# A change to a kernel

A Trainium2 kernel in raw Bass. Each change is traced through the code before it is run; then its result is given, and at the end why.

## The inputs

The reference program's inputs, by name, type and shape:

~~~text
L0_attn_x: float32 [8, 512, 512]
L0_attn_w_attn: float32 [512, 1536]
L0_attn_b_attn: float32 [1536]
L0_attn_w_proj: float32 [512, 512]
L0_attn_b_proj: float32 [512]
L0_ffn_w_fc: float32 [2048, 512]
L0_ffn_w_proj: float32 [512, 2048]
~~~

## The kernel

This version passes the check below. Parts that the changes do not touch are left out, as marked.

~~~python
import numpy as np
from contextlib import ExitStack
import concourse.bass as bass
from concourse import mybir
BATCHES, T, E, HEADS = 8, 512, 512, 16
HD = E // HEADS
F = 4 * E
PARTS = 128
TB = T // PARTS
EC = E // PARTS
FC = F // PARTS
VW = 2 * HD + 1
THETA = 10000.0
W_UP = 16.0
S_UP = W_UP * W_UP
# ... lines 16 to 18 left out
ATTN_SCALE = float(E) ** -0.5
PROJ_K = ATTN_SCALE / S_UP
P_UP = 1.0 / (PROJ_K * BIAS_UP)
EPS_LN, EPS_BIT = 1e-5, 1e-6
NEG = -1.0e30
# ... lines 24 to 38 stand in the diff
    for u in range(FC):
        uses += [("up", u)] if prev else []
# ... lines 41 to 54 left out
N_SETUP = len(general_plan(False, True, True, True))
# ... lines 56 to 61 stand in the diff
    if isinstance(j, int) and j == BATCHES:
        return N_FIRST + N_SETUP + N_USUAL * (BATCHES - 2) + N_NO_NEXT
# ... lines 64 to 68 left out
def need(eng, semaphore, count):
    if not isinstance(count, int) or count > 0:
        eng.wait_ge(semaphore, count)
def build(nc, x, w_attn, b_attn, w_proj, b_proj, w_fc, w_down, rope, out):
# ... lines 73 to 76 left out
    HI, LO = 0, 1
    x_v = x.rearrange("(r p) e -> p r e", p=PARTS)
    out_v = out.rearrange("(r p) e -> r p e", p=PARTS)
    with ExitStack() as ctx:
        def sb(name, shape, dt):
            return ctx.enter_context(nc.sbuf_tensor(name, shape, dt))
        def sem(name):
            return ctx.enter_context(nc.semaphore(name))
# ... lines 85 to 88 left out
        c_sum = sb("c_sum", [PARTS, E], f32)
# ... lines 90 to 100 left out
        mhalf = sb("mhalf", [PARTS, TB], f32)
        qk = sb("qk", [PARTS, 2, HEADS, T], f16)
# ... lines 103 to 107 left out
        xo = sb("xo", [PARTS, TB, E], f32)
# ... lines 109 to 115 stand in the diff
        r_sum = sb("r_sum", [PARTS, TB], f32)
        mx = sb("mx", [PARTS, PARTS], f32)
        m_f = sb("m_f", [HEADS * TB, PARTS], f32)
        m_half = sb("m_half", [HEADS * TB, 2, PARTS], f16)
        bn = sb("bn", [PARTS, 4, TB, 6], f32)
# ... lines 121 to 124 left out
        shift = sb("shift", [PARTS, 4, TB], f32)
        h_negm = sb("h_negm", [PARTS, TB], f32)
# ... lines 127 to 132 stand in the diff
        theta = sb("theta", [PARTS, 2, 2], f32)
        g_sq = sb("g_sq", [PARTS, 2], f32)
        c_fin = sb("c_fin", [PARTS, 1], f32)
        LX, LP, L1, LF = range(4)
# ... lines 137 to 146 left out
        rot2 = temp[:, 2048:4096].rearrange("p (r n) -> p r n", r=2)
# ... lines 148 to 154 stand in the diff
        score = [ctx.enter_context(nc.psum_tensor(f"score{i}", [PARTS, 512], f32)) for i in range(3)]
# ... lines 156 to 158 left out
        SQ_STEPS = 3 * FC
        H_SUM, H_SQ = 264, 268
        x_in, xres_in = sem("x_in"), sem("xres_in")
        wv_in, wp_in, rope_in, rows_in = sem("wv_in"), sem("wp_in"), sem("rope_in"), sem("rows_in")
        wqk_in = [sem(f"wqk_in{c}") for c in range(EC)]
        wfc_in, wdown_in = ([sem(f"{n}{i}") for i in range(PIECES)] for n in ("wfc_in", "wdown_in"))
        stacked = [sem(f"stacked{g}") for g in range(4)]
        shift_rows = sem("shift_rows")
        stored = sem("stored")
        consts, rows_zero, ident_copy, k_rows = (
            sem(n) for n in ("consts", "rows_zero", "ident_copy", "k_rows"))
        wv_hi, wp_hi, rot_cross, rot_step, rot_done, wqk_hi = (
            sem(n) for n in ("wv_hi", "wp_hi", "rot_cross", "rot_step", "rot_done", "wqk_hi"))
        w_low, w_ready, bias_step, bias_cols = (sem(n) for n in ("w_low", "w_ready", "bias_step", "bias_cols"))
        g_sums, g_step, g_total, tern_half, tern_ready, sign_full, sign_drained = (
            sem(n) for n in ("g_sums", "g_step", "g_total", "tern_half", "tern_ready", "sign_full", "sign_drained"))
        c_full, c_ready = sem("c_full"), sem("c_ready")
        g_full, g_drained = sem("g_full"), sem("g_drained")
        s_full, s_drained = sem("s_full"), sem("s_drained")
        pv_full, pv_drained = sem("pv_full"), sem("pv_drained")
        down_full, down_drained = sem("down_full"), sem("down_drained")
# ... lines 180 to 185 stand in the diff
            sem(n) for n in ("m_neg", "m_hi", "o_sums", "o_recip", "o_ready", "x1_ready"))
        bn_done = [sem(f"bn_done{i}") for i in range(4)]
        mv_done = [sem(f"mv_done{i}") for i in range(4)]
        ln_terms = [sem(f"ln_terms{i}") for i in range(4)]
        h_step, h_terms = sem("h_step"), sem("h_terms")
        ln_pow = [sem(f"ln_pow{i}") for i in range(4)]
        ln_ready = [sem(f"ln_ready{i}") for i in range(4)]
        sq_step, out_ready = sem("sq_step"), sem("out_ready")
# ... lines 194 to 214 left out
        def _(sp):
# ... lines 216 to 225 left out
            sp.dma_start(b_row, b_attn[:, 0:2 * E]).then_inc(rows_in, 16)
            sp.dma_start(x1[:, :, :], w_proj.rearrange("(c p) n -> p c n", p=PARTS)).then_inc(wp_in, 16)
            sp.wait_ge(w_low, 2 + EC)
# ... lines 229 to 233 left out
            sp.wait_ge(w_ready, 2)
            sp.dma_start(qk[96:98, 1, :, :], t16[96:98, 0, :].unsqueeze(1).to_broadcast([2, HEADS, T])
# ... lines 236 to 266 stand in the diff
                        src = qkn[HD * i:HD * (i + 1), g % 2, :, :]
                        head = qk[:, :, 4 * g + i, :]
# ... lines 269 to 276 stand in the diff
                            sp.wait_ge(down_full, TB * j)
                        if setup:
                            sp.wait_ge(tern_ready, 2 * FC)
                        row = TB * j if isinstance(j, int) else sp.snap(TB * j)
                        sp.dma_start(xres, x_v[:, bass.ds(row, TB), :]).then_inc(xres_in, 16)
# ... lines 282 to 291 stand in the diff
        def _(pe):
            pe.wait_ge(consts, CONSTS)
            pe.wait_ge(ident_copy, 3)
# ... lines 295 to 300 left out
            def gamma_total(m):
                pe.wait_ge(g_step, 5 * m + 1)
                if m:
                    pe.wait_ge(sign_drained, FC)
                nc.tensor.matmul(down[:, m:m + 1], ones32[:, :], gt[:, m:m + 1], start=True, stop=True
                                 ).then_inc(g_total, 1)
            def sign_turn(n):
# ... lines 308 to 312 left out
                                             t16[:, n % 2, PARTS * c:PARTS * (c + 1)], ident16[:, :])
# ... lines 314 to 328 stand in the diff
                    return mm
# ... lines 330 to 338 left out
                def hidden_sums(u):
                    drained("up", u)
                    for half in (HI, LO):
                        for tb in range(TB):
                            first, final = u == 0 and half == HI, u == FC - 1 and half == LO
                            mm = nc.tensor.matmul(pv[:, H_SUM + tb:H_SUM + tb + 1],
                                                  hT[:, half, u, PARTS * tb:PARTS * (tb + 1)], ones16[:, 0:1],
                                                  start=first and tb == 0, stop=final, skip_group_check=True)
# ... lines 347 to 353 stand in the diff
                    mm.then_inc(hsq_full, 1)
                def ffn_down(tb, part):
                    if part == 0:
                        need(pe, down_drained, TB * (j - 1) + tb)
                    for u in range(4 * part, 4 * part + 4):
                        for half in (HI, LO):
                            mm = nc.tensor.matmul(down[:, :], hT[:, half, u, PARTS * tb:PARTS * (tb + 1)], t2T[:, u, :],
# ... lines 361 to 371 stand in the diff
                            mm = nc.tensor.matmul(bank[:, at:at + n], qk[0:96, 0, u, PARTS * tb:PARTS * (tb + 1)],
                                                  qk[0:96, 1, u, 0:n], start=(at == 0), stop=True,
                                                  skip_group_check=True)
                            at += n
                        mm.then_inc(s_full, 1)
                def scores(h):
                    def part(bank, at, s, t0, t1, start):
                        return nc.tensor.matmul(bank[:, at:at + t1 - t0], qk[0:98, 1, h, PARTS * s:PARTS * (s + 1)],
                                                qk[0:98, 0, h, t0:t1], start=start, stop=True, skip_group_check=True)
# ... lines 381 to 402 stand in the diff
                            for half in (HI, LO):
# ... lines 404 to 407 left out
                    mm.then_inc(pv_full, 1)
                def x_turn(tb):
                    pe.wait_ge(xn_ready, TB * (j + 1) + tb + 1)
                    bank = claim("xT", tb)
                    turn(bank, lambda c: xn[:, tb % 2, PARTS * c:PARTS * (c + 1)]).then_inc(g_full, 1)
# ... lines 413 to 441 left out
                def x2_turn(tb):
                    pe.wait_ge(xn2_ready, TB * j + tb + 1)
                    bank = claim("x2T", tb)
                    turn(bank, lambda c: xn[:, tb % 2, PARTS * c:PARTS * (c + 1)]).then_inc(g_full, 1)
# ... lines 446 to 467 stand in the diff
                    hidden_sums(FC - 2)
                    hidden_sums(FC - 1)
                if here:
                    scores(0)
# ... lines 472 to 477 stand in the diff
                        values(tb)
                    bias_columns()
                    pe.wait_ge(w_low, 2 + EC)
                for h in range(HEADS):
                    if nxt and h in QK_AT:
                        queries_keys(*QK_AT[h])
                    if setup and h == W2_FROM - 1:
# ... lines 485 to 533 stand in the diff
                    for u in range(FC):
                        mm = nc.tensor.matmul(down[:, :], ones16[:, :], t2T[:, u, :], start=(u == 0), stop=(u == FC - 1))
# ... lines 536 to 538 left out
        def _(act):
            def high(out, in_, bias=None, scale=1.0):
                if bias is None:
                    return nc.scalar.activation(out, in_, ACT.Copy, scale=scale)
# ... lines 543 to 548 stand in the diff
                    return gen[general_bank(j, k)]
                def blocks(bank, n=PARTS):
                    return bank[:, :].rearrange("p (c t) -> p c t", t=n)
# ... lines 552 to 558 stand in the diff
                def x_turned(tb):
                    high(xT[:, HI, :, PARTS * tb:PARTS * (tb + 1)], blocks(filled("xT", tb))).then_inc(xT_hi, 1)
                def values(tb):
                    bank = filled("v", tb)
                    if here and tb == 0:
                        act.wait_ge(pv_full, HEADS * (j + 1))
                    high(v_sb[:, tb, :, 0:HD], blocks(bank, HD)).then_inc(v_hi, 1)
                def queries_keys(g, which):
# ... lines 567 to 569 left out
                    if which == 0:
                        need(act, stacked[(g - 2) % 4], 192 * (j + 1 + (1 if g >= 2 else 0)))
                    high(qkn[:, g % 2, 1 + which, :], bank[:, :], bias=qk_bias[:, EC * which + g:EC * which + g + 1]
# ... lines 573 to 586 stand in the diff
                def copy_y(tb):
# ... lines 588 to 590 left out
                def residual(tb):
                    if tb == 0:
                        act.wait_ge(xres_in, 16 * (j + 1))
                    act.wait_ge(ln_ready[LP], TB * j + tb + 1)
# ... lines 595 to 600 stand in the diff
                def x2_turned(tb):
                    high(x2T[:, HI, :, PARTS * tb:PARTS * (tb + 1)], blocks(filled("x2T", tb))).then_inc(x2T_hi, 1)
# ... lines 603 to 623 left out
                for u in range(FC):
                    if prev:
# ... lines 626 to 636 stand in the diff
                                     ).then_inc(wv_hi, 1)
                        x_turned(X_AT[u])
# ... lines 639 to 642 left out
                if nxt and not here:
                    for c in range(EC):
                        act.wait_ge(rot_done, c + 1)
                        high(wa[:, HI, c, 0:2 * E], rot1[:, c % 2, :], scale=W_UP).then_inc(wqk_hi, 1)
# ... lines 647 to 693 left out
        def _(dve):
# ... lines 695 to 730 left out
            def biases():
                dve.wait_ge(bias_step, 3)
                dve.wait_ge(rot_cross, 2 * EC + 2)
                V.tensor_tensor(b_r1, b_r1, b_r2, ALU.add).then_inc(bias_step, 1)
                dve.wait_ge(bias_cols, 1)
                V.tensor_scalar(qk_bias[:, :], down[:, 0:2 * EC], W_UP, None, ALU.mult).then_inc(w_ready, 1)
            def projection_weights():
                dve.wait_ge(wp_hi, 1)
                for c in range(EC):
                    last_op = V.scalar_tensor_tensor(out=wp[:, LO, c, :], in0=x1[:, c, :], scalar=W_UP,
                                                     in1=wp[:, HI, c, :], op0=ALU.mult, op1=ALU.subtract)
# ... lines 742 to 747 stand in the diff
                    return bank[:, :].rearrange("p (c t) -> p c t", t=n)
                def thresholds(m):
# ... lines 750 to 753 left out
                    s0 = 1 + 5 * m
# ... lines 755 to 763 left out
                    if m == 1:
# ... lines 765 to 767 left out
                        dve.wait_ge(g_step, s0 + 6)
# ... lines 769 to 775 left out
                                           op1=ALU.subtract).then_inc(tern_ready, 1)
# ... lines 777 to 783 stand in the diff
                            n = PARTS * (tb + 1)
                            part = score[i][:, at:at + n]
                            op = V.tensor_tensor_reduce(part, part, mask_rows[:, T - n:T], 1.0, -3.0e38, ALU.add,
                                                        ALU.max, mx[:, TB * u + tb:TB * u + tb + 1])
                            at += n
                        op.then_inc(s_drained, 1)
                def halve_maxima():
                    bank = bank_of("shift", 0)
                    dve.wait_ge(g_full, g0 + G["shift", 0] + 1)
                    V.tensor_scalar(m_f[:, :], bank[0:HEADS * TB, 0:PARTS], -1.0 / ROW_UP, P_LIFT * S_UP / ROW_UP,
                                    ALU.mult, ALU.add).then_inc(m_neg, 1)
                    dve.wait_ge(m_neg, j + 1)
                    V.tensor_copy(m_half[:, HI, :], m_f[:, :]).then_inc(m_hi, 1)
                    dve.wait_ge(m_hi, j + 1)
                    low(m_half[:, LO, :], m_f[:, :], m_half[:, HI, :]).then_inc(g_drained, 1)
                def moments(ln, tb):
# ... lines 800 to 823 stand in the diff
                    V.scalar_tensor_tensor(out=h_var[:, :], in0=pv[:, H_SQ:H_SQ + TB], scalar=1.0 / F,
                                           in1=h_msq[:, :], op0=ALU.mult, op1=ALU.subtract).then_inc(h_step, 1)
                    dve.wait_ge(h_step, 3 * (j - 1) + 3)
                    V.tensor_scalar(e_fin[:, :], h_var[:, :], EPS_BIT, c_fin[:, 0:1], ALU.add, ALU.mult
                                    ).then_inc(h_terms, 1)
# ... lines 829 to 839 stand in the diff
                    n = TB * (j - 1) + tb
                    if tb == 0:
                        dve.wait_ge(h_terms, j)
                    dve.wait_ge(mv_done[LF], n + 1)
                    V.tensor_tensor(veps[:, LF, tb:tb + 1], mv[:, LF, tb, 1:2], e_fin[:, tb:tb + 1], ALU.add
                                    ).then_inc(ln_terms[LF], 1)
# ... lines 846 to 855 left out
                    V.scalar_tensor_tensor(out=qkn[:, g % 2, 3 * which, :], in0=bank_of("qk", (g, which))[:, :],
                                           scalar=qk_bias[:, EC * which + g:EC * which + g + 1],
                                           in1=qkn[:, g % 2, 1 + which, :], op0=ALU.add, op1=ALU.subtract
                                           ).then_inc(g_drained, 1)
# ... lines 860 to 879 left out
                def o_low(tb):
                    dve.wait_ge(oT_hi, TB * j + tb + 1)
                    low(oT[:, tb % 2, LO, :, :], blocks(bank_of("oT", tb)), oT[:, tb % 2, HI, :, :]
                        ).then_inc(g_drained, 1)
                def y_moments(tb):
                    n = TB * j + tb
                    dve.wait_ge(y_copied, n + 1)
                    V.bn_stats(bn[:, LP, tb, :], bank_of("proj", tb)[:, :]).then_inc(g_drained, 1)
# ... lines 888 to 894 stand in the diff
                    V.scalar_tensor_tensor(out=x1[:, tb, :], in0=y_sb[:, tb % 2, :], scalar=rstd[:, LP, tb:tb + 1],
                                           in1=xres[:, tb, :], op0=ALU.mult, op1=ALU.add).then_inc(x1_ready, 1)
                    dve.wait_ge(x1_ready, n + 1)
                    V.bn_stats(bn[:, L1, tb, :], x1[:, tb, :]).then_inc(bn_done[L1], 1)
# ... lines 899 to 911 stand in the diff
                    ternary(0)
# ... lines 913 to 927 stand in the diff
                    if nxt and u in X_AT:
                        x_low(X_AT[u])
                    if setup and u + 2 < FC:
# ... lines 931 to 937 stand in the diff
                    value_weights()
# ... lines 939 to 951 left out
                for h in range(HEADS):
                    if nxt and h in QK_AT:
                        qk_low(*QK_AT[h])
                    if setup and h == W2_FROM - 1:
# ... lines 956 to 968 stand in the diff
                    for u in w2_chunks(setup, h):
                        if u + 2 < FC:
                            ternary(FC + u + 2)
# ... lines 972 to 1025 stand in the diff
            run(dve, iteration)
        @block.gpsimd
        def _(pool):
            P = nc.gpsimd
# ... lines 1030 to 1052 left out
            def crossed(out, w, n):
# ... lines 1054 to 1056 left out
                for k in range(2):
                    sin = s2[:, :, k].unsqueeze(1).to_broadcast([n, 2, E // 2])
                    P.tensor_tensor(o2[:, :, :, k], w2[:, :, :, 1 - k], sin, ALU.mult).then_inc(rot_cross, 1)
            def crossed_weights():
# ... lines 1061 to 1065 left out
                    crossed(rot2[:, c % 2, :], wa_in[:, c, 0:2 * E], PARTS)
                pool.wait_ge(rows_in, 80)
# ... lines 1068 to 1073 stand in the diff
                    P.tensor_tensor(rstd[:, ln, tbs], veps[:, ln, tbs], mhalf[:, 0:width], ALU.pow
                                    ).then_inc(ln_pow[ln], 1)
                    pool.wait_ge(ln_pow[ln], n)
                    P.tensor_tensor(shift[:, ln, tbs], negm[:, ln, tbs], rstd[:, ln, tbs], ALU.mult
                                    ).then_inc(ln_ready[ln], 1)
                def power1(ln, b, tb):
# ... lines 1080 to 1085 stand in the diff
                        pool.wait_ge(sq_step, n)
                    whole = acc_add if u else acc
                    P.tensor_tensor(whole[:, :], hT[:, HI, u, :], hT[:, LO, u, :], ALU.add).then_inc(sq_step, 1)
                    pool.wait_ge(sq_step, n + 1)
                    P.tensor_tensor(whole[:, :], whole[:, :], whole[:, :], ALU.mult).then_inc(sq_step, 1 if u else 2)
                    if u:
                        pool.wait_ge(sq_step, n + 2)
                        P.tensor_tensor(acc[:, :], acc[:, :], acc_add[:, :], ALU.add).then_inc(sq_step, 1)
# ... lines 1094 to 1100 left out
                                    ALU.is_lt).then_inc(tern_half, 1)
# ... lines 1102 to 1114 stand in the diff
                if setup:
# ... lines 1116 to 1156 left out
~~~

## The check

Each version is built for the chip and then run in the instruction-level simulator with its race detector on. The run must end, and the outputs must be finite and agree with the reference within bounds. A version can fail by a data race, a semaphore race, a deadlock, NaN or inf, wrong values, a read of memory that it has not written, or a refusal by the build. The simulator fills memory that was never written with NaN and refuses most reads of bytes that still belong to an earlier tile.

## Change 1, to the kernel above

~~~diff
--- before.py
+++ after.py
@@ -24,15 +24,17 @@
 QK_AT = {1: (0, 0), 2: (0, 1), 3: (1, 0), 4: (1, 1), 7: (2, 0), 8: (2, 1), 11: (3, 0), 12: (3, 1)}
 DOWN_AT = {0: [(1, 0)], 5: [(1, 1), (1, 2)], 6: [(1, 3)], 9: [(2, 0), (2, 1)], 10: [(2, 2), (2, 3)],
            13: [(3, 0), (3, 1)], 14: [(3, 2), (3, 3)]}
-FINAL_AT = {8: 1, 12: 2, 15: 3}
+FINAL_AT = {7: 1, 11: 2, 15: 3}
 SQUARES_AT = 6
-FINISH_AT = {6: 0, 9: 1, 13: 2}
+FINISH_AT = {6: 0, 8: 1, 12: 2}
 W2_FROM = 5
-EARLY = 7
-MAX_AT = {0: 7, 1: 8, 3: 9, 4: 10, 6: 11, 7: 12, 9: 13, 10: 14, 12: 15}
-SHIFT_AT = 14
-X_AT = {8: 0, 10: 1, 12: 2, 14: 3}
-X_NORM_AT = 4
+STEP_MAX = {9: 0, 10: 1, 13: 2, 14: 3}
+LATE_MAX = (4, 5, 6)
+EARLY = len(STEP_MAX) + len(LATE_MAX)
+MAX_AT = {0: 7, 2: 8, 4: 9, 6: 10, 8: 11, 9: 12, 10: 13, 11: 14, 12: 15}
+SHIFT_AT = 13
+X_AT = {7: 0, 9: 1, 11: 2, 14: 3}
+X_NORM_AT = 5
 CONSTS = 13
 def general_plan(prev, here, nxt, setup):
     uses = []
@@ -56,6 +58,18 @@
 N_USUAL = len(general_plan(True, True, True, False))
 N_NO_NEXT = len(general_plan(True, True, False, False))
 AFTER_O = N_USUAL - 1 - general_plan(True, True, True, False)["oT", 3]
+def score_plan(here, nxt):
+    uses = [("max", h) for h in range(EARLY, HEADS)] + [("scores", 0)] if here else []
+    for h in range(HEADS):
+        if nxt and here and h in STEP_MAX:
+            uses.append(("next max", STEP_MAX[h]))
+        if here and h + 1 < HEADS:
+            uses.append(("scores", h + 1))
+    if nxt:
+        uses += [("next max", h) for h in (LATE_MAX if here else range(EARLY))]
+    return {use: 3 * k for k, use in enumerate(uses)}
+def score_base(j):
+    return 0 if isinstance(j, int) and j < 0 else 6 * HEADS * j + 3 * EARLY
 def general_base(j):
     if isinstance(j, int) and j <= 0:
         return 0 if j < 0 else N_FIRST
@@ -109,7 +123,6 @@
         xn = sb("xn", [PARTS, 2, E], f32)
         x1 = sb("x1", [PARTS, TB, E], f32)
         probs = sb("probs", [PARTS, 2, 2, 1280], f16)
-        z = sb("z", [PARTS, E], f32)
         acc = sb("acc", [PARTS, T], f32)
         acc_add = sb("acc_add", [PARTS, T], f32)
         oA = sb("oA", [PARTS, TB, HD], f32)
@@ -127,6 +140,7 @@
         h_msq = sb("h_msq", [PARTS, TB], f32)
         h_var = sb("h_var", [PARTS, TB], f32)
         e_fin = sb("e_fin", [PARTS, TB], f32)
+        spare = sb("spare", [PARTS, 1], f32)
         gs = sb("gs", [PARTS, 2 * EC], f32)
         gt = sb("gt", [PARTS, 2], f32)
         gam = sb("gam", [PARTS, 2], f32)
@@ -148,7 +162,7 @@
         b_row, b_r1, b_r2 = (temp[0:1, 4096 + 1024 * i:5120 + 1024 * i] for i in range(3))
         vb_in, pb_in = temp[:, 7168:7680], temp[:, 7680:8192]
         rope_sb = probs[:, 0, :, :].rearrange("p a n -> p (a n)").bitcast(f32)[:, 0:2 * E]
-        m_stage = z[:, 0:PARTS]
+        m_stage = acc[:, 0:PARTS]
         t16 = acc_add[:, :].bitcast(f16).rearrange("p (r e) -> p r e", r=2)
         below = acc[:, :].bitcast(f16).rearrange("p (r e) -> p r e", r=2)
         x2T_junk = x2T[:, 0, :, :].rearrange("p c t -> p (c t)")
@@ -180,6 +194,7 @@
         hsum_full, hsq_full = sem("hsum_full"), sem("hsq_full")
         xn_ready, xT_hi, v_hi, qk_hi, h_full, exp_full = (
             sem(n) for n in ("xn_ready", "xT_hi", "v_hi", "qk_hi", "h_full", "exp_full"))
+        gelu_done = sem("gelu_done")
         oT_hi, y_copied, xb_ready, xn2_ready, x2T_hi, fin_ready = (
             sem(n) for n in ("oT_hi", "y_copied", "xb_ready", "xn2_ready", "x2T_hi", "fin_ready"))
         m_neg, m_hi, o_sums, o_recip, o_ready, x1_ready = (
@@ -236,31 +251,32 @@
                          ).then_inc(k_rows, 16)
             def iteration(j, prev, here, nxt, setup):
                 G, g0 = general_plan(prev, here, nxt, setup), general_base(j)
+                S, s0 = score_plan(here, nxt), score_base(j)
                 if nxt and here:
                     row = TB * (j + 1) if isinstance(j, int) else sp.snap(TB * (j + 1))
                     need(sp, xn_ready, TB * (j + 1))
                     if not setup:
                         sp.wait_ge(g_full, g0 - AFTER_O)
                     sp.dma_start(xo[:, :, :], x_v[:, bass.ds(row, TB), :]).then_inc(x_in, 16)
+                if here:
+                    sp.wait_ge(g_drained, g0 + G["shift", 0] + 1)
+                    for half in (HI, LO):
+                        sp.dma_start(qk[96 + half:97 + half, 0, :, :].rearrange("o h (b t) -> o (h b) t", b=TB),
+                                     m_half[:, half, :]).then_inc(shift_rows, 16)
                 if setup:
                     sp.wait_ge(tern_ready, FC)
                     for i in range(PIECES):
                         sp.dma_start(stage[:, len_piece * i:len_piece * (i + 1)], w_down[PARTS * i:PARTS * (i + 1), :]
                                      ).then_inc(wdown_in[i], 16)
-                if here:
-                    sp.wait_ge(g_drained, g0 + G["shift", 0] + 1)
-                    for half in (HI, LO):
-                        sp.dma_start(qk[96 + half:97 + half, 0, :, :].rearrange("o h (b t) -> o (h b) t", b=TB),
-                                     m_half[:, half, :]).then_inc(shift_rows, 16)
                 def store(tb):
                     row = TB * (j - 1) + tb if isinstance(j, int) else sp.snap(TB * (j - 1) + tb)
                     sp.wait_ge(out_ready, TB * (j - 1) + tb + 1)
-                    sp.dma_start(out_v[bass.ds(row, 1), :, :].rearrange("r p e -> p (r e)"), z[:, :]
+                    sp.dma_start(out_v[bass.ds(row, 1), :, :].rearrange("r p e -> p (r e)"), xn[:, tb % 2, :]
                                  ).then_inc(stored, 16)
                 def stack(g):
                     if here:
                         n = max(4 * g + 3, max(h for h, what in QK_AT.items() if what[0] == g) + 2)
-                        sp.wait_ge(s_full, 96 * j + 48 + 3 * n + 3)
+                        sp.wait_ge(s_full, s0 + S["scores", n] + 3)
                     else:
                         sp.wait_ge(g_drained, g0 + G["qk", (g, 1)] + 1)
                     for i in range(4):
@@ -269,8 +285,6 @@
                         sp.dma_start(head[0:32, :, :], src[:, 1:3, :]).then_inc(stacked[g], 16)
                         sp.dma_start(head[32:64, :, :], src[:, 0:3:2, :]).then_inc(stacked[g], 16)
                         sp.dma_start(head[64:96, :, :], src[:, 1:4:2, :]).then_inc(stacked[g], 16)
-                if prev:
-                    store(0)
                 for g in range(4):
                     if g == 3 and here:
                         if prev:
@@ -282,10 +296,8 @@
                     if nxt:
                         stack(g)
                     if prev:
-                        if g in (0, 1):
-                            store(g + 1)
-                        if g == 3:
-                            store(3)
+                        for tb in ((), (0, 1), (2,), (3,))[g]:
+                            store(tb)
             run(sp, iteration)
             sp.wait_ge(stored, 16 * TB * BATCHES)
         @block.tensor
@@ -314,15 +326,16 @@
                 mm.then_inc(sign_full, 1)
             def iteration(j, prev, here, nxt, setup):
                 G, g0 = general_plan(prev, here, nxt, setup), general_base(j)
+                S, s0 = score_plan(here, nxt), score_base(j)
                 def claim(name, n):
                     k = G[name, n]
                     need(pe, g_drained, g0 + k - 2)
                     return gen[general_bank(j, k)]
                 def drained(name, n):
                     pe.wait_ge(g_drained, g0 + G[name, n] + 1)
-                def claim_score(k):
-                    need(pe, s_drained, 96 * j + k - 2)
-                    return score[k % 3]
+                def claim_score(use, i):
+                    need(pe, s_drained, s0 + S[use] + i - 2)
+                    return score[i]
                 def turn(bank, block, n=EC):
                     for c in range(n):
                         mm = nc.tensor.transpose(bank[:, PARTS * c:PARTS * (c + 1)], block(c), ident32[:, :])
@@ -347,7 +360,7 @@
                     if u == FC - 1:
                         mm.then_inc(hsum_full, 1)
                 def square_sums():
-                    pe.wait_ge(sq_step, SQ_STEPS * j)
+                    pe.wait_ge(sq_step, SQ_STEPS * j if here else SQ_STEPS * (j - 1) + FC - 1)
                     for tb in range(TB):
                         mm = nc.tensor.matmul(pv[:, H_SQ + tb:H_SQ + tb + 1], acc[:, PARTS * tb:PARTS * (tb + 1)],
                                               ones32[:, 0:1], start=True, stop=True)
@@ -361,11 +374,11 @@
                                                   start=(u == 0 and half == HI), stop=(u == FC - 1 and half == LO))
                     if part == 3:
                         mm.then_inc(down_full, 1)
-                def max_pass(u, ahead):
+                def max_pass(u, ahead=0):
                     if u % 4 == 0:
                         pe.wait_ge(stacked[u // 4], 192 * (j + ahead + 1))
                     for i, tbs in enumerate(((3,), (0, 2), (1,))):
-                        bank = claim_score(96 * ahead + 3 * u + i)
+                        bank = claim_score(("next max" if ahead else "max", u), i)
                         at = 0
                         for tb in tbs:
                             n = PARTS * (tb + 1)
@@ -381,22 +394,22 @@
                     if h == 0:
                         pe.wait_ge(k_rows, 16)
                         pe.wait_ge(shift_rows, 32 * (j + 1))
-                    bank = claim_score(48 + 3 * h)
+                    bank = claim_score(("scores", h), 0)
                     nc.tensor.matmul(bank[:, :].rearrange("p (b t) -> p b t", b=TB), identb[:, :],
                                      mask_b[:, :].unsqueeze(1).to_broadcast([PARTS, TB, PARTS]),
                                      start=True, stop=False, skip_group_check=True)
                     for s in range(TB):
                         mm = part(bank, PARTS * s, s, PARTS * s, PARTS * (s + 1), False)
                     mm.then_inc(s_full, 1)
-                    bank = claim_score(48 + 3 * h + 1)
+                    bank = claim_score(("scores", h), 1)
                     part(bank, 0, 0, PARTS, T, True)
                     part(bank, 384, 2, 3 * PARTS, T, False).then_inc(s_full, 1)
-                    bank = claim_score(48 + 3 * h + 2)
+                    bank = claim_score(("scores", h), 2)
                     part(bank, 0, 1, 2 * PARTS, T, True).then_inc(s_full, 1)
                 def weigh(h):
-                    pe.wait_ge(s_drained, 96 * j + 48 + 3 * h + 3)
+                    pe.wait_ge(s_drained, s0 + S["scores", h] + 3)
                     need(pe, pv_drained, HEADS * j + h)
-                    if prev and h == SQUARES_AT:
+                    if prev and here and h == SQUARES_AT:
                         square_sums()
                     for tb in range(TB):
                         for s in range(tb + 1):
@@ -446,22 +459,22 @@
                 if setup:
                     gamma_total(0)
                 for u in range(FC):
-                    if here and u in MAX_AT:
-                        max_pass(MAX_AT[u], 0)
                     if prev:
                         if u == 0:
                             pe.wait_ge(g_drained, g0)
                         up(u)
+                        if u >= 2:
+                            hidden_sums(u - 2)
+                    if here and u in MAX_AT:
+                        max_pass(MAX_AT[u])
                     if setup:
                         sign_turn(u)
                     if here and u == SHIFT_AT:
-                        pe.wait_ge(s_drained, 96 * j + 48)
+                        pe.wait_ge(s_drained, s0 + S["max", HEADS - 1] + 3)
                         bank = claim("shift", 0)
                         nc.tensor.transpose(bank[:, 0:PARTS], mx[:, :], ident32[:, :]).then_inc(g_full, 1)
                     if nxt and u in X_AT:
                         x_turn(X_AT[u])
-                    if prev and u >= 2:
-                        hidden_sums(u - 2)
                 if prev:
                     ffn_down(0, 0)
                     ffn_down(0, 1)
@@ -472,6 +485,8 @@
                 if prev:
                     ffn_down(0, 2)
                     ffn_down(0, 3)
+                    if not here:
+                        square_sums()
                 if nxt and not here:
                     pe.wait_ge(w_low, 2)
                     for tb in range(TB):
@@ -485,49 +500,47 @@
                         gamma_total(1)
                     for u in w2_chunks(setup, h):
                         sign_turn(FC + u)
-                    if prev:
-                        for tb, part in DOWN_AT.get(h, ()):
-                            ffn_down(tb, part)
+                    pieces = DOWN_AT.get(h, ()) if prev else ()
+                    if h and pieces:
+                        ffn_down(*pieces[0])
+                    if here and nxt and h in STEP_MAX:
+                        max_pass(STEP_MAX[h], 1)
+                    for tb, part in pieces[1:]:
+                        ffn_down(tb, part)
                     if here:
                         if h + 1 < HEADS:
                             scores(h + 1)
                         elif nxt:
                             values(0)
                         weigh(h)
-                    elif prev and h == SQUARES_AT:
-                        square_sums()
+                    if h == 0 and pieces:
+                        ffn_down(*pieces[0])
                 if nxt and not here:
                     for u in range(EARLY):
                         max_pass(u, 1)
                 if here:
                     if nxt:
-                        max_pass(0, 1)
                         values(1)
                     o_turn(0)
-                    if nxt:
-                        max_pass(1, 1)
                     o_turn(1)
+                    if nxt:
+                        max_pass(LATE_MAX[0], 1)
                     project(0)
-                    if nxt:
-                        max_pass(2, 1)
                     o_turn(2)
                     project(1)
                     o_turn(3)
                     project(2)
                     project(3)
                     if nxt:
-                        max_pass(3, 1)
                         values(2)
                     x2_turn(0)
                     if nxt:
-                        max_pass(4, 1)
+                        max_pass(LATE_MAX[1], 1)
                         values(3)
                     x2_turn(1)
-                    if nxt:
-                        max_pass(5, 1)
                     x2_turn(2)
                     if nxt:
-                        max_pass(6, 1)
+                        max_pass(LATE_MAX[2], 1)
                     x2_turn(3)
                 if setup:
                     pe.wait_ge(sign_drained, 2 * FC)
@@ -543,6 +556,7 @@
                 return nc.scalar.activation(out, in_, ACT.Identity, bias=bias, scale=scale)
             def iteration(j, prev, here, nxt, setup):
                 G, g0 = general_plan(prev, here, nxt, setup), general_base(j)
+                S, s0 = score_plan(here, nxt), score_base(j)
                 def filled(name, n):
                     k = G[name, n]
                     act.wait_ge(g_full, g0 + k + 1)
@@ -552,7 +566,14 @@
                 def hidden(u):
                     bank = filled("up", u)
                     nc.scalar.activation(hT[:, HI, u, :], bank[:, :], ACT.Gelu, scale=gam[:, 0:1])
-                    nc.scalar.activation(bank[:, :], bank[:, :], ACT.Gelu, scale=gam[:, 0:1]).then_inc(h_full, 1)
+                    whole = nc.scalar.activation(bank[:, :], bank[:, :], ACT.Gelu, scale=gam[:, 0:1])
+                    if not here:
+                        whole.then_inc(gelu_done, 1)
+                        if u >= 3:
+                            act.wait_ge(sq_step, SQ_STEPS * (j - 1) + u - 2)
+                        act.wait_ge(gelu_done, u + 1)
+                        whole = nc.scalar.activation(xn[:, u % 2, :] if u else acc[:, :], bank[:, :], ACT.Square)
+                    whole.then_inc(h_full, 1)
                 def normalise(tb):
                     nc.scalar.activation(xn[:, tb % 2, :], xo[:, tb, :], ACT.Identity, bias=shift[:, LX, tb:tb + 1],
                                          scale=rstd[:, LX, tb:tb + 1]).then_inc(xn_ready, 1)
@@ -573,14 +594,14 @@
                          ).then_inc(qk_hi, 1)
                 def exponents(h):
                     for i, n in enumerate(SCORE_W):
-                        act.wait_ge(s_full, 96 * j + 48 + 3 * h + i + 1)
+                        act.wait_ge(s_full, s0 + S["scores", h] + i + 1)
                         nc.scalar.activation(probs[:, h % 2, HI, 512 * i:512 * i + n], score[i][:, 0:n], ACT.Exp,
                                              scale=1.0 / S_UP)
                         nc.scalar.activation(score[i][:, 0:n], score[i][:, 0:n], ACT.Exp, scale=1.0 / S_UP
                                              ).then_inc(exp_full, 1)
                 def final(tb):
                     act.wait_ge(ln_ready[LF], TB * (j - 1) + tb + 1)
-                    nc.scalar.activation(z[:, :], z[:, :], ACT.Identity, bias=shift[:, LF, tb:tb + 1],
+                    nc.scalar.activation(xn[:, tb % 2, :], xn[:, tb % 2, :], ACT.Identity, bias=shift[:, LF, tb:tb + 1],
                                          scale=rstd[:, LF, tb:tb + 1]).then_inc(fin_ready, 1)
                 def o_turned(tb):
                     high(oT[:, tb % 2, HI, :, :], blocks(filled("oT", tb))).then_inc(oT_hi, 1)
@@ -595,6 +616,8 @@
                     nc.scalar.activation(xres[:, tb, :], xres[:, tb, :], ACT.Identity, bias=shift[:, LP, tb:tb + 1]
                                          ).then_inc(xb_ready, 1)
                 def normalise2(tb):
+                    if tb == 0 and prev:
+                        act.wait_ge(stored, 16 * TB * j)
                     act.wait_ge(ln_ready[L1], TB * j + tb + 1)
                     nc.scalar.activation(xn[:, tb % 2, :], x1[:, tb, :], ACT.Identity, bias=shift[:, L1, tb:tb + 1],
                                          scale=rstd[:, L1, tb:tb + 1]).then_inc(xn2_ready, 1)
@@ -626,11 +649,12 @@
                         hidden(u)
                     if setup:
                         sign_turned(u)
+                    if nxt and u == X_NORM_AT:
+                        act.wait_ge(ln_ready[LX], j + 2)
+                        normalise(0)
+                        normalise(1)
                     if nxt and u in X_AT:
                         if X_AT[u] == 0:
-                            act.wait_ge(ln_ready[LX], j + 2)
-                            normalise(0)
-                            normalise(1)
                             if not here:
                                 act.wait_ge(wv_in, 16)
                                 high(wa[:, HI, :, 2 * E:3 * E], wa_in[:, :, 2 * E:3 * E], scale=W_UP
@@ -742,6 +766,7 @@
                 last_op.then_inc(w_ready, 1)
             def iteration(j, prev, here, nxt, setup):
                 G, g0 = general_plan(prev, here, nxt, setup), general_base(j)
+                S, s0 = score_plan(here, nxt), score_base(j)
                 def bank_of(name, n):
                     return gen[general_bank(j, G[name, n])]
                 def blocks(bank, n=PARTS):
@@ -777,7 +802,9 @@
                 def hidden_low(u):
                     dve.wait_ge(h_full, FC * (j - 1) + u + 1)
                     low(hT[:, LO, u, :], bank_of("up", u)[:, :], hT[:, HI, u, :]).then_inc(g_drained, 1)
-                def maxima(u):
+                def maxima(u, ahead=0):
+                    dve.wait_ge(s_full, s0 + S["next max" if ahead else "max", u] + 3)
+                    V.tensor_copy(spare[:, :], mhalf[:, 0:1])
                     for i, tbs in enumerate(((3,), (0, 2), (1,))):
                         at = 0
                         for tb in tbs:
@@ -800,24 +827,27 @@
                     V.tensor_scalar(negm[:, ln, tb:tb + 1], bn[:, ln, tb, 1:2], bn[:, ln, tb, 4:5], -0.5,
                                     ALU.add, ALU.mult)
                     V.bn_aggr(mv[:, ln, tb, :], bn[:, ln, tb, :]).then_inc(mv_done[ln], 1)
-                def terms(ln, tbs, var_ops, n):
+                def terms(ln, tbs, *var_ops):
                     V.tensor_scalar(veps[:, ln, tbs], mv[:, ln, tbs, 1], *var_ops).then_inc(ln_terms[ln], 1)
-                def x_moments():
-                    dve.wait_ge(x_in, 16 * (j + 2))
-                    for tb in range(TB):
-                        V.bn_stats(bn[:, LX, tb, :], xo[:, tb, :]).then_inc(bn_done[LX], 1)
-                    dve.wait_ge(bn_done[LX], TB * (j + 2))
-                    for tb in range(TB):
-                        moments(LX, tb)
-                    dve.wait_ge(mv_done[LX], TB * (j + 2))
-                    terms(LX, slice(0, TB), (EPS_LN, None, ALU.add), 0)
+                def x_moments(tb):
+                    if tb == 0:
+                        dve.wait_ge(x_in, 16 * (j + 2))
+                    V.bn_stats(bn[:, LX, tb, :], xo[:, tb, :]).then_inc(bn_done[LX], 1)
+                    dve.wait_ge(bn_done[LX], TB * (j + 1) + tb + 1)
+                    moments(LX, tb)
+                    if tb == TB - 1:
+                        dve.wait_ge(mv_done[LX], TB * (j + 2))
+                        terms(LX, slice(0, TB), EPS_LN, None, ALU.add)
                 def hidden_mean():
                     dve.wait_ge(hsum_full, j)
+                    if not here:
+                        dve.wait_ge(hsq_full, j)
                     V.tensor_scalar(h_negm[:, :], pv[:, H_SUM:H_SUM + TB], -1.0 / F, None, ALU.mult
                                     ).then_inc(h_step, 1)
                     dve.wait_ge(h_step, 3 * (j - 1) + 1)
                 def hidden_variance():
-                    dve.wait_ge(pv_full, HEADS * j + SQUARES_AT + 1 if here else HEADS * BATCHES)
+                    if here:
+                        dve.wait_ge(pv_full, HEADS * j + SQUARES_AT + 1)
                     dve.wait_ge(hsq_full, j)
                     V.tensor_tensor(h_msq[:, :], h_negm[:, :], h_negm[:, :], ALU.mult).then_inc(h_step, 1)
                     dve.wait_ge(h_step, 3 * (j - 1) + 2)
@@ -829,11 +859,11 @@
                 def final(tb):
                     n = TB * (j - 1) + tb
                     dve.wait_ge(down_full, n + 1)
-                    need(dve, stored, 16 * n)
-                    V.scalar_tensor_tensor(out=z[:, :], in0=c_sum[:, :], scalar=h_negm[:, tb:tb + 1],
+                    need(dve, stored, 16 * (n - 1))
+                    V.scalar_tensor_tensor(out=xn[:, tb % 2, :], in0=c_sum[:, :], scalar=h_negm[:, tb:tb + 1],
                                            in1=down[:, :], op0=ALU.mult, op1=ALU.add).then_inc(down_drained, 1)
                     dve.wait_ge(down_drained, n + 1)
-                    V.bn_stats(bn[:, LF, tb, :], z[:, :]).then_inc(bn_done[LF], 1)
+                    V.bn_stats(bn[:, LF, tb, :], xn[:, tb % 2, :]).then_inc(bn_done[LF], 1)
                     dve.wait_ge(bn_done[LF], n + 1)
                     moments(LF, tb)
                 def final_terms(tb):
@@ -888,7 +918,7 @@
                     dve.wait_ge(g_drained, g0 + G["proj", tb] + 1)
                     moments(LP, tb)
                     dve.wait_ge(mv_done[LP], n + 1)
-                    terms(LP, slice(tb, tb + 1), (EPS_LN / PROJ_K ** 2, None, ALU.add), n)
+                    terms(LP, slice(tb, tb + 1), EPS_LN / PROJ_K ** 2, None, ALU.add)
                 def first_sum(tb):
                     n = TB * j + tb
                     dve.wait_ge(xb_ready, n + 1)
@@ -899,13 +929,11 @@
                     dve.wait_ge(bn_done[L1], n + 1)
                     moments(L1, tb)
                     dve.wait_ge(mv_done[L1], n + 1)
-                    terms(L1, slice(tb, tb + 1), (1.0 + EPS_BIT, EPS_LN * EPS_BIT, ALU.mult, ALU.add), n)
+                    terms(L1, slice(tb, tb + 1), 1.0 + EPS_BIT, EPS_LN * EPS_BIT, ALU.mult, ALU.add)
                 def x2_low(tb):
                     dve.wait_ge(x2T_hi, TB * j + tb + 1)
                     cols = slice(PARTS * tb, PARTS * (tb + 1))
                     low(x2T[:, LO, :, cols], blocks(bank_of("x2T", tb)), x2T[:, HI, :, cols]).then_inc(g_drained, 1)
-                def scored(h, b):
-                    dve.wait_ge(s_full, 96 * b + 3 * h + 3)
                 if setup:
                     thresholds(0)
                     dve.wait_ge(k_rows, 16)
@@ -913,15 +941,13 @@
                     ternary(1)
                 for u in range(FC):
                     if here and u in MAX_AT:
-                        scored(MAX_AT[u], j)
+                        maxima(MAX_AT[u])
                     if prev:
                         hidden_low(u)
-                    if here and u in MAX_AT:
-                        maxima(MAX_AT[u])
                     if here and u == SHIFT_AT:
                         halve_maxima()
-                    if nxt and u == X_NORM_AT:
-                        x_moments()
+                    if nxt and u < TB:
+                        x_moments(u)
                     if nxt and not here and u == X_NORM_AT:
                         rotation(0)
                         rotation(1)
@@ -931,7 +957,11 @@
                         ternary(u + 2)
                 if prev:
                     hidden_mean()
+                    if not here:
+                        hidden_variance()
                     final(0)
+                    if not here:
+                        final_terms(0)
                 if here:
                     probs_low(0)
                 if nxt and not here:
@@ -956,13 +986,15 @@
                         thresholds(1)
                         ternary(FC)
                         ternary(FC + 1)
-                    if prev and h == SQUARES_AT:
+                    if prev and here and h == SQUARES_AT:
                         hidden_variance()
                         final_terms(0)
                     if prev and h in FINAL_AT:
                         final(FINAL_AT[h])
                         final_terms(FINAL_AT[h])
                     if here:
+                        if nxt and h in STEP_MAX:
+                            maxima(STEP_MAX[h], 1)
                         head_output(h)
                         if h + 1 < HEADS:
                             probs_low(h + 1)
@@ -972,54 +1004,36 @@
                 if nxt and not here:
                     projection_weights()
                     for u in range(EARLY):
-                        scored(u, j + 1)
-                        maxima(u)
+                        maxima(u, 1)
                 if here:
                     if nxt:
                         v_low(0)
-                        scored(0, j + 1)
                         v_low(1)
-                        maxima(0)
                     o_low(0)
-                    if nxt:
-                        scored(1, j + 1)
                     o_low(1)
                     if nxt:
-                        maxima(1)
+                        maxima(LATE_MAX[0], 1)
                     y_moments(0)
-                    if nxt:
-                        scored(2, j + 1)
                     o_low(2)
-                    if nxt:
-                        maxima(2)
                     y_moments(1)
+                    o_low(3)
                     first_sum(0)
-                    o_low(3)
                     y_moments(2)
                     first_sum(1)
                     y_moments(3)
                     first_sum(2)
                     if nxt:
-                        scored(3, j + 1)
                         v_low(2)
-                        maxima(3)
                     first_sum(3)
-                    if nxt:
-                        scored(4, j + 1)
                     x2_low(0)
                     if nxt:
-                        maxima(4)
+                        maxima(LATE_MAX[1], 1)
                         v_low(3)
-                    if nxt:
-                        scored(5, j + 1)
                     x2_low(1)
-                    if nxt:
-                        maxima(5)
-                        scored(6, j + 1)
                     x2_low(2)
-                    if nxt:
-                        maxima(6)
                     x2_low(3)
+                    if nxt:
+                        maxima(LATE_MAX[2], 1)
                 if setup:
                     dve.wait_ge(c_full, 1)
                     V.tensor_copy(c_sum[:, :], down[:, :]).then_inc(c_ready, 1)
@@ -1068,6 +1082,7 @@
                 crossed(b_r2, b_row, 1)
             def iteration(j, prev, here, nxt, setup):
                 G, g0 = general_plan(prev, here, nxt, setup), general_base(j)
+                S, s0 = score_plan(here, nxt), score_base(j)
                 def power(ln, tbs, terms_n, n):
                     pool.wait_ge(ln_terms[ln], terms_n)
                     width = tbs.stop - tbs.start
@@ -1080,6 +1095,13 @@
                     n = TB * b + tb + 1
                     power(ln, slice(tb, tb + 1), n, n)
                 def squares(u):
+                    if not here:
+                        if u:
+                            pool.wait_ge(h_full, FC * (j - 1) + u + 1)
+                            if u >= 2:
+                                pool.wait_ge(sq_step, SQ_STEPS * (j - 1) + u - 1)
+                            P.tensor_tensor(acc[:, :], acc[:, :], xn[:, u % 2, :], ALU.add).then_inc(sq_step, 1)
+                        return
                     pool.wait_ge(g_drained, g0 + G["up", u] + 1)
                     n = SQ_STEPS * (j - 1) + 3 * u
                     if u:
@@ -1102,13 +1124,13 @@
                 def finish(tb):
                     n = TB * (j - 1) + tb
                     pool.wait_ge(fin_ready, n + 1)
-                    P.tensor_tensor(z[:, :], z[:, :], x1[:, tb, :], ALU.add).then_inc(out_ready, 1)
+                    P.tensor_tensor(xn[:, tb % 2, :], xn[:, tb % 2, :], x1[:, tb, :], ALU.add).then_inc(out_ready, 1)
                 for u in range(FC):
                     if prev:
                         squares(u)
                     if setup:
                         under(u)
-                    if nxt and u == (X_NORM_AT + 2 if setup else 2):
+                    if nxt and u == (5 if setup else 2):
                         power(LX, slice(0, TB), j + 2, j + 2)
                 if nxt and not here:
                     crossed_weights()
~~~

### Trace

1. The hunks, in order.
 - Schedule tables: FINAL_AT, FINISH_AT, MAX_AT, SHIFT_AT 13, X_AT, X_NORM_AT 5; new STEP_MAX and LATE_MAX, with EARLY = 4 + 3 = 7.
 - `score_plan` and `score_base`: new numbering of the three score PSUM banks over `s_full` and `s_drained`.
 - `z` [128,512] goes; `spare` [128,1] comes; `m_stage` moves to `acc`; `gelu_done` is new.
 - SP: shift-row DMAs before the w_down loads; stores read `xn[:, tb % 2, :]`; stores 0 and 1 follow stack(1), 2 follows stack(2), 3 follows stack(3).
 - PE: claims by plan; last-iteration squares; max passes inside the head loop; `hidden_sums` earlier.
 - ACT: a third activation (Square) when not `here`; `final` in `xn`; normalise at u=5; `normalise2` waits `stored`.
 - DVE: `maxima` waits for all three banks and copies into `spare`; `x_moments` split per tb; `final` in `xn`, with a `stored` wait one DMA looser; new tail order.
 - Pool: last-iteration adds into `acc`; `finish` in `xn`; LX power at u=5 in setup.

2. Do the score counts meet? The first iteration (j=-1) has 7 next-max uses, 21 counts from base 0. `score_base(0)` = 21. A usual iteration has 9 max uses (7..15), 16 scores and 7 next max, so 32 uses and 96 counts; `score_base(1)` = 117. Bank i always belongs to count 3k+i, so `return score[i]` agrees with `- 2`, which demands that the same bank's previous use has drained. In loop h, PE runs `max_pass(STEP_MAX[h], 1)` then `scores(h + 1)`, the plan's order. Closed.

3. Does the in-head max pass deadlock? At h=9, `max_pass(0, 1)` waits `stacked[0]`. stack(0) has n = max(3, 2+2) = 4, so it waits for scores(4), issued by PE at h=3. DVE's `maxima(0, 1)` comes before `head_output(9)`, and PE's pass comes before `weigh(9)`. Its banks were last used by scores(9), drained by `probs_low(9)` in DVE's loop 8. Pass 4, after the loop, needs stack(1), with n=7. No cycle.

4. Can the FC loop lock, now that DVE takes `maxima` before `hidden_low(u)`? PE runs `up(u)`, `hidden_sums(u - 2)`, then the max pass. `hidden_sums(u - 2)` needs `hidden_low(u - 2)`, an earlier trip on DVE. `up(u)` needs the general use three back, also from earlier trips (the middle of the plan is left out, but its uses carry the table's names). At u=13 the shift waits for max 15, which ran at u=12. Closed.

5. Setup at j=0: shift DMAs precede `sp.wait_ge(tern_ready, FC)`. `halve_maxima` at u=13 needs no w_down piece, and second-half ternaries start in head loop 4. Pool's LX power at u=5 follows DVE's `x_moments(3)` at u=3, and ACT waits for it at its u=5. Closed.

6. Last iteration, j=8. ACT writes Square into `acc` at u=0 and `xn[:, u % 2]` after that; Pool adds for u=1..15, 15 increments, matching `SQ_STEPS * (j - 1) + FC - 1` = 336+15. ACT at u=3 waits for 337, the add of u=1, which freed `xn[1]`. Pool waits `h_full`, raised after the Square, and for u>=2 the previous add. `gelu_done` orders the in-place read. `hidden_mean` waits `hsq_full` before reading PSUM `pv`, so DVE does not meet PE's square sums there. Closed.

7. Is `xn` free when `final` writes it? With `nxt`, x_turn(2) and x_turn(3) are the last readers; DVE's `x_low` waits `xT_hi`, which follows `g_full`, in trips 11 and 14. final(0) comes after the loop. On the other side, `normalise2(0)` waits `stored` >= 64j; exactly 4j stores have then been issued, so only full completion of all meets it. Closed.

8. `spare` is written on DVE from `mhalf`, both SBUF at matching partitions. The next write follows a wait on `s_full`, whose max pass had to claim banks drained by DVE ops that come after the previous write. The writer of `mhalf` and DVE's wait for the constants are left out. `m_stage` users are left out too, so nothing can be decided there.

9. What meets the looser wait in `final`? Before, `need(dve, stored, 16 * n)` with one buffer `z` let no second store start until the previous one was complete. Now it is `need(dve, stored, 16 * (n - 1))`. For j=1:
 - tb=0, n=0: no wait. tb=1, n=1: count 0, no wait.
 - SP after stack(1): store(0) waits `out_ready` 1, store(1) waits `out_ready` 2; each issues a DMA with `.then_inc(stored, 16)`. Neither waits for the other's completion. final(1) on DVE does not wait for store(0).
 - tb=2, n=2, DVE loop 11: waits `stored` >= 16, then overwrites `xn[:, 0, :]`, the source of store(0).

10. Is there another line that orders store(0) before store(1), or store(1) after that wait? `out_ready` comes from Pool's `finish`, which waits `fin_ready` from ACT's `final`, which waits `ln_ready[LF]`; none looks at `stored`. stack(2) waits `s_full`. The next `stored` wait is `normalise2`, after the heads. So both DMAs can be in flight on one semaphore when DVE tests for 16.

11. What does the count mean then? The Trainium skill's DMA page says up to 16 engines each post +1 independently, and warns by name that two in-flight DMAs sharing one semaphore can satisfy a wait before the first has landed; it calls for one semaphore per in-flight slot. Both stores use the SP queue, but the same page says completion is not FIFO per issuing engine. So 16 may be part of store(0) and part of store(1), and the wait does not prove that `xn[0]` has been read out.

12. The same holds at tb=3: `stored` >= 32 while stores 0, 1 and 2 may be in flight, before `xn[1]` is overwritten. Other shared semaphores here wait for the whole group (`stacked` 192 for twelve DMAs, `shift_rows` 32 for two), while `wqk_in` and `wfc_in` have one per piece. Only `stored` now has an intermediate wait over several outstanding DMAs.

13. Weighing. Counts, banks, schedules and the last-iteration squares close. The fault to expect is the ambiguous `stored` wait in `final(2)` of iteration 1, which increments of either store can meet; the unprotected overwrite of `xn` is its consequence, so the semaphore race should be reported first. Doubt remains because real timing separates the stores from head 11 by several heads, and a detector that trusted a queue's order would accept it.

Verdict before the run: it fails with a semaphore race (chance of passing: 33 in 100).

### Result

The version failed with a semaphore race.

~~~text
SemaphoreRace: DVE (I-9000) waits for semaphore $123 stored >= 16, which can be met by SP (I-222) (incremented it to 16) and also by SP (I-224) (incremented it to 32): on hardware the wait may pass after either.
~~~

## Trying a fix

Steps 9 to 11 found it: DVE's `stored` >= 16 is `final(2)` of iteration 1, and SP I-222 and I-224 are store(0) and store(1). Making SP wait for all earlier stores orders the increments and keeps both `xn` buffers and the looser DVE wait.

~~~diff
--- before.py
+++ after.py
@@ -272,4 +272,5 @@
                     row = TB * (j - 1) + tb if isinstance(j, int) else sp.snap(TB * (j - 1) + tb)
                     sp.wait_ge(out_ready, TB * (j - 1) + tb + 1)
+                    need(sp, stored, 16 * (TB * (j - 1) + tb))
                     sp.dma_start(out_v[bass.ds(row, 1), :, :].rearrange("r p e -> p (r e)"), xn[:, tb % 2, :]
                                  ).then_inc(stored, 16)
~~~

Store n now starts only once `stored` is 16 * n, so its increments follow those counted by `final(n + 1)`, which waits for 16 * n; `final(3)` is cured the same way. The added wait asks only for stores already issued, so no cycle arises, and no space or count changes. The first iteration's count is 0 and is skipped by `need`. A fault hidden behind this one, perhaps in the left-out uses of `acc`, is the main risk. Chance of passing: 84 in 100.

The patched version passed the check.

The run confirms that the added SP wait satisfies the detector; the patched version was not run on a chip. It cures the fault, with more order than needed: `store(1)` waits for `store(0)` although they read different halves of `xn`, so their overlap is given up. That I-222 and I-224 are `store(0)` and `store(1)` of iteration 1 follows from the counts 16 and 32: of the printed lines only `store` increments `stored`. "The first iteration's count is 0" holds for `store(0)` only; its others are 16, 32 and 48.

## Why change 1 failed

For a wait for at least a count, an increment that it did not count is safe when ordered after the wait or after the counted increments; that of `store(1)` was neither. The Trainium skill's DMA page backs this: on a chip 16 could mix shares of both stores, so DVE may overwrite rows still being read (not run). Before the change, `16 * n` on the single buffer `z` left one store in flight.

The trace in hindsight. The verdict before the run was right, and by the right cause. Steps 9 to 11 decided it: two unordered stores, then a wait for 16.

Step 10 is false in "The next `stored` wait is `normalise2`, after the heads": after the wait in `final(2)` the next is `final(3)` in head loop 15, for 32, as step 12 itself has it. The finding does not depend on it.

The `stored` >= 32 fault of step 12 is not in the patched version: SP issues `store(2)` only once `stored` has reached 32, so its increments follow those that `final(3)` counts.

Steps 3, 4, 7, 8 and 12 rested partly on left-out lines, among them the bodies of `probs_low` and `x_low`. The result settles step 13's doubt whether the detector trusts a queue's order: for the increments of these two stores on one semaphore it does not.

To carry over. When a change turns one output buffer into two and loosens a DMA-completion wait by one transfer, check how many DMAs on that semaphore can be outstanding at the wait. If one that the wait does not count can be among them, and its increments are ordered neither after the wait nor after the counted ones, the count does not show which DMA has completed. Each slot can have its own semaphore, the wait can ask for the full count of all that are outstanding, or the uncounted DMA can be made to start after the wait or after the counted DMAs have completed. Starting it after the counted DMAs have completed gives up its overlap with them.
